# A change to a kernel

A Trainium2 kernel in raw Bass. Each change is traced through the code before it is run; then its result is given, and at the end why.

## The inputs

From the reference program:

~~~python
kernel_name = 'mk_prb_d1_jaxref_r8_4c99b2'
~~~

The reference program's inputs, by name, type and shape:

~~~text
L0_attn_x: float32 [8, 512, 128]
L0_attn_ln_w: float32 [128]
L0_attn_ln_b: float32 [128]
L0_attn_uv_w: float32 [640, 128]
L0_attn_uv_b: float32 [640]
L0_attn_gamma: float32 [2, 128]
L0_attn_beta: float32 [2, 128]
L0_attn_w: float32 [127]
L0_attn_o_w: float32 [128, 256]
L0_attn_o_b: float32 [128]
L0_ffn_W_router: float32 [128, 8]
L0_ffn_W_up: float32 [8, 128, 512]
L0_ffn_W_down: float32 [8, 512, 128]
L0_ffn_W_sh_up: float32 [128, 512]
L0_ffn_W_sh_down: float32 [512, 128]
~~~

## The kernel

This version passes the check below. Parts that the changes do not touch are left out, as marked.

~~~python
from contextlib import ExitStack
import numpy as np
import concourse.bass as bass
from concourse import mybir
from concourse.bass import ds
F32 = mybir.dt.float32
F32R = mybir.dt.float32r
I32 = mybir.dt.int32
ALU = mybir.AluOpType
ACT = mybir.ActivationFunctionType
AX = mybir.AxisListType
P = 128
B, T, D = 8, 512, 128
NT = B * T // P
TB = T // P
EU = 256
S = 128
HALF = S // 2
NE, H, TOPK = 8, 512, 2
HC = H // P
WREL = 127
EPS = 1e-5
START = 1
SLOT_TILES = TOPK * NT + NE
X0, ROW_W = 2, D + 4
SENT_W = D + 2
FIRST = 4
ROUNDS = 1 + NE
SPARE = 1 + TOPK * NT * P
RESULT_ROWS = SPARE + SLOT_TILES * P + NT * P
# ... lines 31 to 44 stand in the diff
    part = np.arange(HALF, dtype=np.float32) / np.float32(HALF)
    inv = np.power(10000.0, part.astype(np.float64)).astype(np.float32)
    angle = (np.arange(T, dtype=np.float32)[None, :] * inv[:, None]).astype(np.float64)
    c[:, C_COS:C_COS + T] = np.concatenate([np.cos(angle), np.cos(angle)])
    c[:, C_SIN:C_SIN + T] = np.concatenate([-np.sin(angle), np.sin(angle)])
    return c
def build(nc, x, ln_w, ln_b, uv_w, uv_b, gamma, beta, w, o_w, o_b,
          w_router, w_up, w_down, w_sh_up, w_sh_down, consts, out):
    x_v = x.rearrange("b (t p) d -> p (b t) d", p=P)
# ... lines 54 to 60 stand in the diff
        def sb(name, shape, dt=F32):
            return ctx.enter_context(nc.sbuf_tensor(name, shape, dt))
        def bank(name):
            return ctx.enter_context(nc.psum_tensor(name, [P, 512], F32))
        def sem(name):
            return ctx.enter_context(nc.semaphore(name))
        uvw_hi, uvw_lo = sb("uvw_hi", [P, UVC], F32R), sb("uvw_lo", [P, UVC], F32R)
# ... lines 68 to 72 left out
        x_all = sb("x_all", [P, NT, D])
        xs2 = sb("xs2", [P, TB, D])
# ... lines 75 to 80 left out
        cos_sin = sb("cos_sin", [P, 2, T])
        base_qk = sb("base_qk", [P, 2, 2, T])
        bias_t = sb("bias_t", [P, BIAS_W])
        cst = sb("cst", [P, C_COS])
# ... lines 85 to 91 stand in the diff
            n = int(np.prod(shape))
            v = work[:, at:at + n]
            names = "abcd"[:len(shape)]
            return v.rearrange(f"p ({' '.join(names)}) -> p {' '.join(names)}", **dict(zip(names, shape)))
        xs1 = cut(0, (NT, ROW_W))
# ... lines 97 to 100 left out
        stage = cut(N_ROWS + 6656, (2, H))
        early = wdn[:, :, :, :].rearrange("p e c d -> p (e c d)")
        def early_cut(at, shape):
            n = int(np.prod(shape))
            names = "abcd"[:len(shape)]
            return early[:, at:at + n].rearrange(f"p ({' '.join(names)}) -> p {' '.join(names)}", **dict(zip(names, shape)))
        others, first, second, chosen, prod, place = [early_cut(k * NT * NE, (NT, NE)) for k in range(6)]
        best = early_cut(1536, (TOPK, NT))
# ... lines 109 to 115 stand in the diff
        spare_g = g[:, :, :].rearrange("p t d -> p (t d)")
        uvt_v, lnb_bc = spare_g[:, 0:EU], spare_g[:, EU:EU + P]
        hid, hid_t = cut(9344, (2, H)), cut(10368, (2, H))
        slot_y = cut(11392, (4, D))
        sx_hi, sx_lo = sb("sx_hi", [P, 2 * P], F32R), sb("sx_lo", [P, 2 * P], F32R)
        half = [w[:, :, :].rearrange("p e h -> p (e h)").bitcast(F32).rearrange("p (b k t d) -> p b k t d", b=B // 2, k=TOPK, t=TB)
                for w in (wup_hi, wup_lo)]
        picked = [half[b * 2 // B][:, b % (B // 2)] for b in range(B)]
        slot_x = sb("slot_x", [P, 2, 2, ROW_W])
# ... lines 125 to 131 stand in the diff
        uvb_c, uvbias = sb("uvb_c", [P, 4]), sb("uvbias", [P, 4])
        vb_bc = sb("vb_bc", [P, EU])
        gam, gam_sw = sb("gam", [P, 2]), sb("gam_sw", [P, 2])
        bet, bet_sw = sb("bet", [P, 2]), sb("bet_sw", [P, 2])
        wr = sb("wr", [P, NE])
# ... lines 137 to 147 left out
        banks = [bank(f"bank{i}") for i in range(8)]
        ld = {n: sem(f"ld_{n}") for n in
              ("ident", "cst", "lnw", "lnb", "lnb_c", "cols", "turn_cols", "wr", "ob", "wide", "cos_sin", "uv", "ow", "x0", "x1", "x2", "x3", "w", "dist", "bias")}
        ld_w = [sem(f"ld_w{i}") for i in range(ROUNDS)]
        ld_wdn = sem("ld_wdn")
# ... lines 153 to 160 stand in the diff
        w_hi_made, w_lo_made = sem("w_hi_made"), sem("w_lo_made")
        var_made, inv_made = sem("var_made"), sem("inv_made")
        stat_chain, route_chain = sem("stat_chain"), sem("route_chain")
        rx_copied, logits_made, probs_made = (
# ... lines 165 to 171 stand in the diff
        base_made, rot1_made, rot2_made, qk_made, qk_hi_made, qk_lo_made = (
            sem("base_made"), sem("rot1_made"), sem("rot2_made"), sem("qk_made"), sem("qk_hi_made"), sem("qk_lo_made"))
        kern_biased, kern_made, av_done = sem("kern_biased"), sem("kern_made"), sem("av_done")
        g_made = sem("g_made")
        sh_relu, sh_made, shdn_done = sem("sh_relu"), sem("sh_made"), sem("shdn_done")
        ld_shdn = sem("ld_shdn")
# ... lines 178 to 192 left out
            if r == 0:
                return (shup_hi if hi else shup_lo)[:, :].rearrange(chunks, c=HC)
            return (wup_hi if hi else wup_lo)[:, r - 1, :].rearrange(chunks, c=HC)
# ... lines 196 to 219 stand in the diff
        def ring(name, b):
            return banks[AT[name, b] % 4]
        def ready(name, b):
            return AT[name, b] + 1
        P_AV, P_OUT, P_ROUTE = banks[4:6], banks[6], banks[7]
        P_SX, P_UP, P_HT, P_Y = (banks[0], banks[7]), banks[1:3], banks[3:5], banks[5:7]
# ... lines 226 to 253 left out
        def fetch(eng, b, k):
            eng.dma_start(picked[b][:, k], results_v[:, k, b * TB:(b + 1) * TB, :]).then_inc(fetched[b], 16)
        @block.sync
# ... lines 257 to 273 stand in the diff
            sp.dma_start(shdn[:, :, :], w_sh_down.rearrange("(c p) d -> p c d", p=P)).then_inc(ld_shdn, 16)
            def load_up(r):
                if r >= 2:
                    sp.wait_ge(w_lo_made, r - 1)
                sp.dma_start(stage[:, r % 2, :], w_up[r - 1]).then_inc(ld_w[r], 16)
# ... lines 279 to 304 left out
            for b in range(B):
                sp.wait_ge(sum_made, b + 1)
                if b == LAST:
                    sp.wait_ge(mixed, START + B)
                sp.dma_start(out_v[:, b * TB:(b + 1) * TB, :], x_all[:, b * TB:(b + 1) * TB, :]).then_inc(stored, 16)
            sp.wait_ge(stored, B * 16)
        @block.scalar
# ... lines 312 to 355 stand in the diff
            def routing_copied(g):
                act.wait_ge(ring_ready, ready("rt", g))
                if g >= 2:
                    act.wait_ge(logits_made, g - 1)
                act.copy(route_xt[g % 2].rearrange("p t d -> p (t d)"), ring("rt", g)[:, :]).then_inc(rx_copied, 1)
            def routing_probs():
                act.wait_ge(logits_made, B)
                act.activation(probs[:, :, :].rearrange("p t e -> p (t e)"), P_ROUTE[:, 0:NT * NE], ACT.Sigmoid)\
                   .then_inc(probs_made, 1)
# ... lines 365 to 369 left out
            def first_rows_hi(b):
                act.copy(x1_hi[:, :], of_ring("x1", b)).then_inc(x1_hi_made, 1)
# ... lines 372 to 382 left out
            def v_silu(b):
                for n in range(2):
                    act.wait_ge(v_biased, START + b * 2 + (n + 1))
                    act.wait_ge(av_done, START + b * TB)
                    part = vf[:, 2 * n:2 * n + 2, :].rearrange("p t e -> p (t e)")
                    act.activation(v[:, 2 * n:2 * n + 2, :].rearrange("p t e -> p (t e)"), part, ACT.Silu).then_inc(v_made, 1)
            def u_silu(b):
                act.wait_ge(g_made, START + b * 2)
                for n in range(2):
                    act.activation(ut[:, n, :], of_ring(f"u{n}", b), ACT.Silu, bias=uvbias[:, n:n + 1])\
                       .then_inc(ut_made, 1)
            def shared_relu(b, c):
                product = of_ring(f"sh{c}", b)
                act.wait_ge(shdn_done, START + b * HC + (c - 1) if c >= 2 else START + b * HC)
                act.activation(sh[:, c % 2, :], product, ACT.Relu).then_inc(sh_relu, 1)
            def shared_square(b, c):
                act.wait_ge(sh_relu, START + b * HC + (c + 1))
                act.activation(sh[:, c % 2, :], sh[:, c % 2, :], ACT.Square).then_inc(sh_made, 1)
            def output_out(b):
                act.wait_ge(out_acc, START + b + 1)
                if b >= 1:
# ... lines 404 to 466 stand in the diff
            act.wait_ge(mixed, START + LAST)
            act.wait_ge(w_lo_made, ROUNDS)
            def step(s, j, _):
# ... lines 470 to 490 left out
        def _(dve):
            for s in (qk_made, qk_lo_made, mixed, g_made, kern_biased, x2_lo_made, x1_lo_made, v_biased, rot2_made):
                dve.sem_inc(s, START)
            count = {}
            def link(chain, ins):
                count[chain.name] = count.get(chain.name, 0) + 1
# ... lines 497 to 503 stand in the diff
                dve.wait_ge(ld[f"x{c}"], 16)
                for k in range(a, z):
                    count[stat_chain.name] = count.get(stat_chain.name, 0) + 1
                    dve.bn_stats(st[:, k, :], x_all[:, k, :]).then_inc(stat_chain, 1)
            def variances(tiles):
                dve.wait_ge(stat_chain, count[stat_chain.name])
                mean, apart, var = mean_s[:, tiles], mean_d[:, tiles], var_s[:, tiles]
                dve.tensor_tensor(mean, st[:, tiles, 1], st[:, tiles, 4], ALU.add)
                dve.tensor_tensor(apart, st[:, tiles, 1], st[:, tiles, 4], ALU.subtract)
                link(stat_chain, dve.tensor_tensor(var, st[:, tiles, 2], st[:, tiles, 5], ALU.add))
                dve.tensor_scalar(neg_mean[:, tiles], mean, -0.5, None, ALU.mult)
# ... lines 515 to 537 stand in the diff
                last.then_inc(xs2_made, 1)
            def second_rows_lo(b):
                dve.wait_ge(x2_hi_made, b + 1)
                dve.tensor_tensor(x2_lo[:, :], ring("x2", b)[:, :], x2_hi[:, :].bitcast(F32), ALU.subtract).then_inc(x2_lo_made, 1)
            def first_rows_lo(b):
                dve.wait_ge(x1_hi_made, b + 1)
                dve.tensor_tensor(x1_lo[:, :], ring("x1", b)[:, :], x1_hi[:, :].bitcast(F32), ALU.subtract).then_inc(x1_lo_made, 1)
# ... lines 545 to 553 left out
            def routing_first():
                dve.wait_ge(probs_made, 1)
                dve.wait_ge(ld["dist"], 16)
                select(0, first, probs[:, :, :])
            def routing_second():
                link(route_chain, dve.scalar_tensor_tensor(others.rearrange(flat), first.rearrange(flat), -2.0,
                                                           probs[:, :, :].rearrange(flat), ALU.mult, ALU.add))
                select(1, second, others)
                dve.tensor_tensor(chosen.rearrange(flat), first.rearrange(flat), second.rearrange(flat), ALU.add)\
                   .then_inc(chosen_made, 1)
# ... lines 564 to 612 left out
            def rotate_sum(b):
                dve.wait_ge(rot1_made, b + 1)
                dve.wait_ge(rot2_made, START + b + 1)
                dve.tensor_tensor(rot1, rot1, rot2, ALU.add).then_inc(qk_made, 1)
# ... lines 617 to 620 left out
            def v_bias(b):
                dve.wait_ge(v_made, START + b * 2)
                for n in range(2):
                    dve.wait_ge(ring_ready, ready(f"v{n}", b))
                    dve.tensor_tensor(vf[:, 2 * n:2 * n + 2, :], ring(f"v{n}", b)[:, :].rearrange("p (t e) -> p t e", t=2),
                                      vb_bc[:, :].unsqueeze(1).broadcast_to([P, 2, EU]), ALU.add).then_inc(v_biased, 1)
# ... lines 627 to 650 left out
            def weights_lo(r):
                dve.wait_ge(w_hi_made, r + 1)
                dve.tensor_tensor(part_of("lo", r), staged(r), part_of("hi", r).bitcast(F32), ALU.subtract).then_inc(w_lo_made, 1)
            def combine(b):
                rows = x_all[:, b * TB:(b + 1) * TB, :]
                dve.wait_ge(fetched[b], TOPK * 16)
                dve.tensor_tensor(rows, rows, picked[b][:, 0], ALU.add).then_inc(half_sum, 1)
                dve.wait_ge(half_sum, b + 1)
                dve.tensor_tensor(rows, rows, picked[b][:, 1], ALU.add).then_inc(sum_made, 1)
# ... lines 660 to 718 stand in the diff
            dve.tensor_tensor(uv_lnb[:, 0:2, :], uv_raw[:, 0:2, :], by_lnb, ALU.mult).then_inc(uvb_parts, 1)
# ... lines 720 to 748 stand in the diff
            mix(LAST - 1)
            dve.wait_ge(w_lo_made, ROUNDS)
# ... lines 751 to 780 left out
            gate(LAST)
            for b in (3, 4, 5, 6, LAST):
                combine(b)
# ... lines 784 to 811 stand in the diff
            for t in range(NT):
                for k in range(TOPK):
                    at = slice(k * 2, k * 2 + SENT_W)
# ... lines 815 to 827 left out
        def _(pe):
# ... lines 829 to 838 left out
            for c in range(2):
                last = pe.transpose(banks[5][:, c * P:(c + 1) * P], uv_raw[:, 4 + c, :], ident)
            last.then_inc(uv_turned, 1)
            def output_weights():
                pe.wait_ge(ld["ow"], 16)
                pe.wait_ge(uvw_made, 1)
                for c in range(2):
                    last = pe.transpose(banks[5][:, c * P:(c + 1) * P], ow_raw[:, c, :], ident)
                last.then_inc(ow_turned, 1)
# ... lines 848 to 860 stand in the diff
                    n = (g * TB + t) * NE
                    last = pe.matmul(P_ROUTE[:, n:n + NE], route_xt[g % 2][:, t, :], wr[:, :], start=True, stop=True)
                last.then_inc(logits_made, 1)
# ... lines 864 to 872 left out
            def ring_free(name, b):
                if AT[name, b] >= 4:
                    by, of = RING[AT[name, b] - 4]
                    if by == "rt":
                        pe.wait_ge(rx_copied, of + 1)
                    else:
# ... lines 879 to 885 stand in the diff
                last.then_inc(ring_ready, 1)
            def uv_part(name, b, at):
                ring_free(name, b)
                product(ring(name, b)[:, :], uvw_hi[:, at:at + P], uvw_lo[:, at:at + P], x2_hi[:, :], x2_lo[:, :])\
                    .then_inc(ring_ready, 1)
            def v_part(b, n):
                ring_free(f"v{n}", b)
                for t in range(2):
                    rows = slice((2 * n + t) * P, (2 * n + t + 1) * P)
                    last = product(ring(f"v{n}", b)[:, t * EU:(t + 1) * EU], x2_hi[:, rows], x2_lo[:, rows],
                                   uvw_hi[:, EU:2 * EU], uvw_lo[:, EU:2 * EU])
                last.then_inc(ring_ready, 1)
            def shared_up(b, c):
                ring_free(f"sh{c}", b)
                product(ring(f"sh{c}", b)[:, :], shup_hi[:, c * P:(c + 1) * P], shup_lo[:, c * P:(c + 1) * P],
                        x1_hi[:, :], x1_lo[:, :]).then_inc(ring_ready, 1)
# ... lines 902 to 909 left out
            def values(b, j):
                pe.wait_ge(kern_made, b * TB + (j + 1))
                if j == 0:
                    pe.wait_ge(v_made, START + b * 2 + 2)
                    pe.wait_ge(g_made, START + b * 2)
                for e in range(2):
                    last = pe.matmul(P_AV[e][:, :], v[:, j, e * P:(e + 1) * P], kern[:, j, :], start=(j == 0), stop=(j == TB - 1))
                last.then_inc(av_done, 1)
            def output(b):
                for e in range(2):
                    pe.wait_ge(g_made, START + b * 2 + (e + 1))
                    last = pe.matmul(P_OUT[:, :], ow[:, e * D:(e + 1) * D], g[:, e, :], start=False, stop=(e == 1))
                last.then_inc(out_acc, 1)
            def output_turned(b):
                pe.wait_ge(out_t_made, START + b + 1)
                ring_free("fin", b)
# ... lines 926 to 961 stand in the diff
                scores(b, 1)
# ... lines 963 to 1020 stand in the diff
            pe.wait_ge(mixed, START + LAST)
            pe.wait_ge(ld_wdn, 16 * (NE // 2))
# ... lines 1023 to 1031 left out
            def step(s, j, experts):
# ... lines 1033 to 1040 left out
                if n.exists():
# ... lines 1042 to 1044 left out
                    for c in range(HC):
                        last = pe.transpose(P_HT[h][:, c * P:(c + 1) * P], hid[:, h, c * P:(c + 1) * P], ident)
# ... lines 1047 to 1092 left out
~~~

## The check

Each version is built for the chip and then run in the instruction-level simulator with its race detector on. The run must end, and the outputs must be finite and agree with the reference within bounds. A version can fail by a data race, a semaphore race, a deadlock, NaN or inf, wrong values, a read of memory that it has not written, or a refusal by the build. The simulator fills memory that was never written with NaN and refuses most reads of bytes that still belong to an earlier tile.

## Change 1, to the kernel above

~~~diff
--- before.py
+++ after.py
@@ -31,14 +31,13 @@
 BIAS_W = T + (TB - 1) * P
 UVC = 768
 BASE, BSW = 512, 640
-C_ID, C_LT, C_REV, C_ORDER, C_ROW = 0, 128, 256, 384, 392
+C_ID, C_LT, C_ORDER, C_ROW = 0, 128, 256, 264
 C_COS = C_ROW + SLOT_TILES
 C_SIN = C_COS + T
 C_W = C_SIN + T
 def shape_constants():
     c = np.zeros((P, C_W), np.float32)
     c[:, C_ID:C_ID + P] = np.eye(P)
-    c[:, C_REV:C_REV + P] = np.eye(P)[::-1]
     c[:, C_LT:C_LT + P] = np.triu(np.ones((P, P)), 1)
     c[:, C_ORDER:C_ORDER + NE] = NE - np.arange(NE)
     c[:, C_ROW:C_ROW + SLOT_TILES] = SPARE + np.arange(P)[:, None] + P * np.arange(SLOT_TILES)[None, :]
@@ -54,7 +53,7 @@
     out_v = out.rearrange("b (t p) d -> p (b t) d", p=P)
     slots_in = nc.dram_tensor("slots_in", (SLOT_TILES * P, ROW_W), F32).ap()
     results = nc.dram_tensor("results", (RESULT_ROWS, D), F32).ap()
-    by_distance = nc.dram_tensor("by_distance", (1, 2 * T), F32).ap()
+    by_distance = nc.dram_tensor("by_distance", (P, 2 * T), F32).ap()
     slots_in_v = slots_in.rearrange("(s p) d -> p s d", p=P)
     results_v = results[1:SPARE].rearrange("(k n p) d -> p k n d", k=TOPK, p=P)
     with ExitStack() as ctx:
@@ -85,7 +84,7 @@
         ident, below = cst[:, C_ID:C_ID + P], cst[:, C_LT:C_LT + P]
         ones = sb("ones", [P, P])
         zeros = sb("zeros", [P, ROW_W])
-        w_sb = sb("w_sb", [1, WREL])
+        w_sb = sb("w_sb", [P, WREL])
         N_ROWS = NT * ROW_W
         work = sb("work", [P, N_ROWS + 7680])
         def cut(at, shape):
@@ -109,7 +108,7 @@
         after = early_cut(1600, (SLOT_TILES, NE))
         sums = early_cut(2176, (2, 16 + NT, NE))
         route_xt = early_cut(2944, (TB, D)), early_cut(3456, (TB, D))
-        dist_row = early[0:1, 0:2 * T]
+        dist_row = early[:, 0:2 * T]
         st = early_cut(1024, (NT, 6))
         uv_raw, ow_raw = early_cut(2944, (6, P)), early_cut(2944 + 768, (2, P))
         lnb_row, uv_lnb = early_cut(1216, (P,)), early_cut(2176, (4, P))
@@ -125,7 +124,8 @@
         row_sum, spare_row = sb("row_sum", [P, 8, 2]), sb("spare_row", [P, 2])
         dest = sb("dest", [P, 8], I32)
         mean_s, mean_d, var_s = sb("mean_s", [P, NT]), sb("mean_d", [P, NT]), sb("var_s", [P, NT])
-        neg_mean, minus_half = sb("neg_mean", [P, NT]), sb("minus_half", [P, 2, NT])
+        neg_mean, minus_half = sb("neg_mean", [P, NT]), sb("minus_half", [P, NT])
+        shift, var_eps = sb("shift", [P, NT]), sb("var_eps", [P, NT])
         inv, per_var = sb("inv", [P, 2, NT]), sb("per_var", [P, NT])
         inv1, inv2 = inv[:, 0], inv[:, 1]
         lnw_c, lnb_c, ob_c = sb("lnw_c", [P, 1]), sb("lnb_c", [P, 1]), sb("ob_c", [P, 1])
@@ -153,8 +153,7 @@
         zero_filled = sem("zero_filled")
         tokens_sent = [sem(f"tokens_sent{k}") for k in range(TOPK)]
         zeros_set = sem("zeros_set")
-        pads_set, dist_made, bias_turned = sem("pads_set"), sem("dist_made"), sem("bias_turned")
-        bias_kept = sem("bias_kept")
+        pads_set, dist_made = sem("pads_set"), sem("dist_made")
         uv_turned, uv_copied, uv_bias_mm = sem("uv_turned"), sem("uv_copied"), sem("uv_bias_mm")
         vb_made, lnb_made, uvb_parts, uvb_made = sem("vb_made"), sem("lnb_made"), sem("uvb_parts"), sem("uvb_made")
         uvw_made, ow_turned, ow_made, silu_loaded = sem("uvw_made"), sem("ow_turned"), sem("ow_made"), sem("silu_loaded")
@@ -165,7 +164,7 @@
             sem("rx_copied"), sem("logits_made"), sem("probs_made"))
         chosen_made, counted = sem("chosen_made"), sem("counted")
         slots_made, routed = sem("slots_made"), sem("routed")
-        xs2_made, xs1_made = sem("xs2_made"), sem("xs1_made")
+        xs2_made, xs1_made, xs1_act, shift_made = sem("xs2_made"), sem("xs1_made"), sem("xs1_act"), sem("shift_made")
         ring_ready = sem("ring_ready")
         x2_hi_made, x2_lo_made, x1_hi_made, x1_lo_made = sem("x2_hi_made"), sem("x2_lo_made"), sem("x1_hi_made"), sem("x1_lo_made")
         silu_b_made, ut_made, v_biased, v_made = sem("silu_b_made"), sem("ut_made"), sem("v_biased"), sem("v_made")
@@ -196,24 +195,21 @@
         def staged(r):
             return stage[:, r % 2, :].rearrange("p (c d) -> p c d", c=HC)
         LAST = B - 1
-        RING = [("x2", 0), ("base", 0), ("bsw", 0), ("x1", 0), ("rt", 0)]
+        RING = [("x1", 0), ("x2", 0), ("base", 0), ("bsw", 0), ("rt", 0)]
         for b in range(B):
-            up, gates = [("sh0", b), ("sh1", b)], [("u0", b), ("u1", b)]
-            RING += [("v0", b), ("v1", b)] + (up + gates if b > 0 else gates + up)
-            RING += [("rt", 4)] if b == 1 else []
-            RING += [("qk0", b), ("qk1", b)]
-            RING += [("rt", 5)] if b == 1 else []
-            RING += [("qk2", b), ("qk3", b)]
-            RING += [("sh2", b), ("sh3", b)]
-            RING += [("rt", 1)] if b == 0 else []
+            values, up, gates, rt = [("v0", b), ("v1", b)], [("sh0", b), ("sh1", b)], [("u0", b), ("u1", b)], [("rt", g) for g in range(B)]
+            if b == 0:
+                RING += gates + up + values
+            elif b == 1:
+                RING += values + [rt[5]] + up + [rt[6]] + gates + [rt[7]]
+            else:
+                RING += values + up + gates
+            RING += [("qk0", b), ("qk1", b), ("qk2", b), ("qk3", b), ("sh2", b), ("sh3", b)]
             RING += [("fin", b - 1)] if 0 < b < LAST else []
-            if b < B - 1:
-                RING += [("x2", b + 1)]
-                RING += [("rt", 6)] if b == 1 else []
-                RING += [("base", b + 1), ("bsw", b + 1)]
-                RING += [("rt", 2)] if b == 0 else [("rt", 7)] if b == 1 else []
-                RING += [("x1", b + 1)]
-                RING += [("rt", 3)] if b == 0 else []
+            if b == 0:
+                RING += [rt[1], ("x2", 1), rt[2], ("base", 1), ("bsw", 1), rt[3], ("x1", 1), rt[4]]
+            elif b < LAST:
+                RING += [("x2", b + 1), ("base", b + 1), ("bsw", b + 1), ("x1", b + 1)]
             if b >= LAST - 1:
                 RING += [("fin", b)]
         AT = {slot: n for n, slot in enumerate(RING)}
@@ -257,17 +253,24 @@
         def _(sp):
             def load_rows(c, a, z):
                 sp.dma_start(x_all[:, a:z, :], x_v[:, a:z, :]).then_inc(ld[f"x{c}"], 16)
-            sp.dma_start(w_sb[:, :], w.rearrange("(a n) -> a n", a=1)).then_inc(ld["w"], 16)
+            def cols(dst, src):
+                sp.dma_start(dst, src, allow_slow_non_contiguous=True).then_inc(ld["cols"], 16)
+            sp.dma_start(w_sb[:, :], w.rearrange("(a n) -> a n", a=1).broadcast_to([P, WREL])).then_inc(ld["w"], 16)
             load_rows(0, 0, FIRST)
-            load_rows(1, FIRST, 12)
             for dst, dst_sw, src in ((gam, gam_sw, gamma), (bet, bet_sw, beta)):
                 for to, of in ((dst[:, :], src), (dst_sw[0:HALF, :], src[:, HALF:S]), (dst_sw[HALF:S, :], src[:, 0:HALF])):
                     sp.dma_start(to, of.rearrange("a s -> s a"), allow_slow_non_contiguous=True).then_inc(ld["turn_cols"], 16)
+            load_rows(1, FIRST, 12)
+            cols(uvb_c[:, 0:2], uv_b[0:EU].rearrange("(a p) -> p a", p=P))
+            cols(uvb_c[:, 2:3], uv_b[2 * EU:2 * EU + S].rearrange("(p a) -> p a", a=1))
+            cols(uvb_c[0:HALF, 3:4], uv_b[2 * EU + HALF:2 * EU + S].rearrange("(p a) -> p a", a=1))
+            cols(uvb_c[HALF:S, 3:4], uv_b[2 * EU:2 * EU + HALF].rearrange("(p a) -> p a", a=1))
+            sp.dma_start(cos_sin[:, :, :], consts[:, C_COS:C_W].rearrange("p (a t) -> p a t", a=2)).then_inc(ld["cos_sin"], 16)
             sp.dma_start(vb_bc[:, :], uv_b[EU:2 * EU].rearrange("(a e) -> a e", a=1).broadcast_to([P, EU])).then_inc(ld["wide"], 16)
+            load_rows(2, 12, 20)
             sp.wait_ge(ld["dist"], 16)
-            sp.dma_start(bias_t[:, :], bass.AP(by_distance.tensor, by_distance.offset, [[1, P], [1, BIAS_W]])).then_inc(ld["bias"], 16)
-            sp.dma_start(cos_sin[:, :, :], consts[:, C_COS:C_W].rearrange("p (a t) -> p a t", a=2)).then_inc(ld["cos_sin"], 16)
-            load_rows(2, 12, 20)
+            shifted = bass.AP(by_distance.tensor, by_distance.offset + P - 1, [[2 * T - 1, P], [1, BIAS_W]])
+            sp.dma_start(bias_t[:, :], shifted).then_inc(ld["bias"], 16)
             sp.dma_start(wr[:, :], w_router, allow_slow_non_contiguous=True).then_inc(ld["wr"], 16)
             load_rows(3, 20, NT)
             sp.dma_start(ob_c[:, :], o_b.rearrange("(p a) -> p a", a=1), allow_slow_non_contiguous=True).then_inc(ld["ob"], 16)
@@ -312,44 +315,39 @@
         def _(act):
             for s in (base_made, out_t_made, sh_relu, sh_made, silu_b_made, ut_made, v_made):
                 act.sem_inc(s, START)
-            def cols(dst, src):
-                act.dma_start(dst, src, allow_slow_non_contiguous=True).then_inc(ld["cols"], 16)
             act.dma_start(ident, consts[:, C_ID:C_ID + P]).then_inc(ld["ident"], 16)
             act.dma_start(uv_raw[:, 0:5, :], uv_w.rearrange("(c p) h -> p c h", p=P)).then_inc(ld["uv"], 16)
             act.dma_start(uv_raw[0:HALF, 5, :], uv_w[2 * EU + HALF:2 * EU + S]).then_inc(ld["uv"], 16)
             act.dma_start(uv_raw[HALF:S, 5, :], uv_w[2 * EU:2 * EU + HALF]).then_inc(ld["uv"], 16)
+            act.dma_start(stage[:, 0, :], w_sh_up).then_inc(ld_w[0], 16)
             as_col = "(p a) -> p a"
             act.dma_start(lnw_c[:, :], ln_w.rearrange(as_col, a=1), allow_slow_non_contiguous=True).then_inc(ld["lnw"], 16)
-            act.dma_start(lnb_row, ln_b.rearrange("(a h) -> a h", a=1).broadcast_to([P, D])).then_inc(ld["lnb"], 16)
-            cols(uvb_c[:, 0:2], uv_b[0:EU].rearrange("(a p) -> p a", p=P))
-            cols(uvb_c[:, 2:3], uv_b[2 * EU:2 * EU + S].rearrange(as_col, a=1))
-            cols(uvb_c[0:HALF, 3:4], uv_b[2 * EU + HALF:2 * EU + S].rearrange(as_col, a=1))
-            cols(uvb_c[HALF:S, 3:4], uv_b[2 * EU:2 * EU + HALF].rearrange(as_col, a=1))
             act.wait_ge(dist_made, 1)
             act.dma_start(by_distance, dist_row[:, :]).then_inc(ld["dist"], 16)
+            act.dma_start(lnb_row, ln_b.rearrange("(a h) -> a h", a=1).broadcast_to([P, D])).then_inc(ld["lnb"], 16)
             act.dma_start(lnb_c[:, :], ln_b.rearrange(as_col, a=1), allow_slow_non_contiguous=True).then_inc(ld["lnb_c"], 16)
             act.dma_start(ow_raw, o_w.rearrange("p (c e) -> p c e", c=2)).then_inc(ld["ow"], 16)
-            act.dma_start(stage[:, 0, :], w_sh_up).then_inc(ld_w[0], 16)
             act.dma_start(cst[:, C_LT:C_COS], consts[:, C_LT:C_COS]).then_inc(ld["cst"], 16)
             act.wait_ge(zeros_set, 1)
             act.activation(silu_b[:, 0, 0:1], zeros[:, 0:1], ACT.Silu).then_inc(silu_loaded, 1)
             def turned_weights():
                 act.wait_ge(uv_turned, 1)
                 act.wait_ge(ld["lnw"], 16)
+                act.activation(uvw_hi[:, 512:UVC], banks[5][:, 0:UVC - 512], ACT.Copy, scale=lnw_c[:, :]).then_inc(uv_copied, 1)
                 act.activation(uvw_hi[:, 0:512], banks[4][:, :], ACT.Copy, scale=lnw_c[:, :]).then_inc(uv_copied, 1)
-                act.activation(uvw_hi[:, 512:UVC], banks[5][:, 0:UVC - 512], ACT.Copy, scale=lnw_c[:, :]).then_inc(uv_copied, 1)
             def value_weights():
-                act.wait_ge(uvw_made, 1)
+                act.wait_ge(uvw_made, 2)
                 act.copy(uvt_v, banks[4][:, EU:2 * EU])
                 act.wait_ge(ld["lnb_c"], 16)
                 act.copy(lnb_bc, lnb_c[:, :].broadcast_to([P, P])).then_inc(lnb_made, 1)
             def output_weights():
                 act.wait_ge(ow_turned, 1)
                 act.copy(ow[:, :], banks[5][:, 0:2 * D]).then_inc(ow_made, 1)
-            def score_bias_kept():
-                act.wait_ge(bias_turned, 2)
-                for n in range(2):
-                    act.copy(bias_t[:, n * (BIAS_W // 2):(n + 1) * (BIAS_W // 2)], banks[4 + n][:, 0:BIAS_W // 2]).then_inc(bias_kept, 1)
+            def norm(g):
+                act.wait_ge(shift_made, {1: 1, 2: 2, 3: 2, 4: 2}.get(g, 3))
+                for t in range(g * TB, g * TB + TB):
+                    last = act.activation(xs1[:, t, X0:X0 + D], x_all[:, t, :], ACT.Identity, bias=shift[:, t:t + 1], scale=inv1[:, t:t + 1])
+                last.then_inc(xs1_act, 1)
             def weights_hi(r):
                 act.wait_ge(ld_w[r], 16)
                 act.copy(part_of("hi", r), staged(r)).then_inc(w_hi_made, 1)
@@ -404,63 +402,64 @@
                     act.wait_ge(ring_ready, ready("fin", b - 1))
                 act.activation(out_t, P_OUT[:, :], ACT.Identity, bias=ob_c[:, :]).then_inc(out_t_made, 1)
             def turn(b, first, last, route):
-                if first:
-                    u_silu(b)
                 act.wait_ge(qk_made, START + b + 1)
                 act.copy(qk_hi[:, :, :].rearrange("p a t -> p (a t)"),
                          rot1.rearrange("p a t -> p (a t)")).then_inc(qk_hi_made, 1)
-                if first:
-                    v_silu(b)
-                    shared_relu(b, 0)
-                    shared_relu(b, 1)
-                else:
-                    shared_relu(b, 0)
-                    shared_relu(b, 1)
-                    v_silu(b)
+                if route == 1:
+                    routing_copied(5)
+                shared_relu(b, 0)
+                shared_relu(b, 1)
+                if route == 1:
+                    routing_copied(6)
+                v_silu(b)
+                if not first:
                     u_silu(b)
+                if route == 1:
+                    routing_copied(7)
                 shared_square(b, 0)
                 shared_square(b, 1)
-                if route == 1:
-                    routing_copied(4)
                 if 0 < b < LAST:
                     output_out(b - 1)
                 if route == 1:
-                    routing_copied(5)
-                if 4 <= route < LAST:
-                    weights_hi(3 * route - 11)
-                    weights_hi(3 * route - 10)
-                    if route < LAST - 1:
-                        weights_hi(3 * route - 9)
+                    routing_probs()
+                if 3 <= route < LAST:
+                    weights_hi(2 * route - 5)
+                    weights_hi(2 * route - 4)
                 shared_relu(b, 2)
                 shared_relu(b, 3)
+                if route == 0:
+                    norm(1)
+                    norm(2)
+                    routing_copied(1)
                 if not last:
                     second_rows_hi(b + 1)
-                if route == 0:
-                    routing_copied(1)
                 shared_square(b, 2)
                 shared_square(b, 3)
-                if route == 1:
-                    routing_copied(6)
+                if route == 0:
+                    norm(3)
+                    norm(4)
+                    routing_copied(2)
                 if not last:
                     base_silu(b + 1)
+                    if route == 0:
+                        routing_copied(3)
                     first_rows_hi(b + 1)
                 if route == 0:
-                    routing_copied(2)
-                    routing_copied(3)
-                if route == 1:
-                    routing_copied(7)
-                    routing_probs()
+                    routing_copied(4)
+                    norm(5)
+                    norm(6)
+                    norm(7)
             turned_weights()
+            first_rows_hi(0)
             second_rows_hi(0)
+            weights_hi(0)
             value_weights()
-            output_weights()
             act.wait_ge(uvb_made, 1)
             act.wait_ge(ld["turn_cols"], 6 * 16)
             base_silu(0)
-            first_rows_hi(0)
-            weights_hi(0)
-            score_bias_kept()
             routing_copied(0)
+            u_silu(0)
+            output_weights()
             act.wait_ge(ld["ob"], 16)
             sequence_turns(act, turn)
             output_out(LAST - 1)
@@ -497,7 +496,7 @@
                 ins.then_inc(chain, 1)
                 dve.wait_ge(chain, count[chain.name])
             dve.memset(zeros[:, :], 0.0).then_inc(zeros_set, 1)
-            dve.memset(minus_half[:, :, :], -0.5).then_inc(pads_set, 1)
+            dve.memset(minus_half[:, :], -0.5).then_inc(pads_set, 1)
             dve.memset(ones[:, :], 1.0)
             dve.memset(ends[:, :, :], 0.0)
             def statistics(c, a, z):
@@ -515,23 +514,26 @@
                 dve.tensor_scalar(var, var, 1.0 / D, None, ALU.mult)
                 link(stat_chain, dve.tensor_tensor(apart, apart, apart, ALU.mult))
                 link(stat_chain, dve.scalar_tensor_tensor(var, apart, 0.25, var, ALU.mult, ALU.add))
-                link(stat_chain, dve.tensor_scalar(inv1[:, tiles], var, EPS, None, ALU.add))
-                link(stat_chain, dve.reciprocal(per_var[:, tiles], inv1[:, tiles]))
+                link(var_made, dve.tensor_scalar(var_eps[:, tiles], var, EPS, None, ALU.add))
+                link(stat_chain, dve.reciprocal(per_var[:, tiles], var_eps[:, tiles]))
                 link(stat_chain, dve.tensor_tensor(inv2[:, tiles], var, per_var[:, tiles], ALU.mult))
+                count[var_made.name] += 1
                 dve.tensor_scalar(inv2[:, tiles], inv2[:, tiles], EPS, None, ALU.add).then_inc(var_made, 1)
             statistics(0, 0, FIRST)
             variances(slice(0, FIRST))
             def first_norm(b):
-                dve.wait_ge(inv_made, (1, 2, 3, 3, 3, 5, 5, 5)[b])
+                dve.wait_ge(inv_made, 1)
                 for t in range(b * TB, b * TB + TB):
                     last = dve.tensor_scalar(xs1[:, t, X0:X0 + D], x_all[:, t, :], neg_mean[:, t:t + 1], inv1[:, t:t + 1],
                                              ALU.add, ALU.mult)
                 last.then_inc(xs1_made, 1)
             def second_norm(b, first=False):
-                if not first:
+                if first:
+                    dve.wait_ge(xs1_made, 1)
+                else:
                     dve.wait_ge(ring_ready, ready("x2", b - 1))
-                dve.wait_ge(xs1_made, b + 1)
-                dve.wait_ge(inv_made, (1, 2, 4, 4, 4, 6, 6, 6)[b])
+                    dve.wait_ge(xs1_act, b)
+                dve.wait_ge(inv_made, (2, 4, 7, 7, 7, 8, 8, 8)[b])
                 for t in range(TB):
                     n = b * TB + t
                     last = dve.tensor_scalar(xs2[:, t, :], xs1[:, n, X0:X0 + D], inv2[:, n:n + 1], None, ALU.mult)
@@ -660,59 +662,58 @@
             def turn(b, first, last, route):
                 if 0 < b < LAST:
                     gate(b - 1)
-                if not first:
-                    rotate_sum(b)
-                    v_bias(b)
+                v_bias(b)
                 qk_split(b)
                 if route == 0:
-                    variances(slice(FIRST, 20))
-                    dve.wait_ge(bias_kept, 2)
-                if route == 1:
-                    first_norm(5)
+                    statistics(2, 12, 20)
+                    dve.wait_ge(ld["bias"], 16)
                 kernel_square(b, 0)
                 kernel_square(b, 1)
                 if route == 0:
-                    first_norm(1)
-                if not last:
+                    variances(slice(FIRST, 20))
+                elif not last:
                     second_norm(b + 1)
                 kernel_square(b, 2)
                 kernel_square(b, 3)
                 if route == 0:
-                    first_norm(2)
-                    first_norm(3)
+                    second_norm(1)
                     statistics(3, 20, NT)
                 if route == 1:
-                    first_norm(6)
-                    first_norm(7)
+                    routing_first()
                 if route == 2:
-                    routing_first()
+                    routing_counts()
                 if route == 3:
-                    routing_counts()
-                if route == 4:
                     routing_owners()
-                if 4 <= route < LAST:
-                    weights_lo(3 * route - 11)
+                if 3 <= route < LAST:
+                    weights_lo(2 * route - 5)
                 if not last:
                     second_rows_lo(b + 1)
                 if 0 < b < LAST:
                     mix(b - 1)
                 if route == 0:
                     variances(slice(20, NT))
-                    first_norm(4)
+                if route == 1:
+                    routing_second()
                 if route == 2:
-                    routing_second()
-                if route == 3:
                     routing_tiles()
                     routing_slots()
-                if 4 <= route < LAST:
-                    weights_lo(3 * route - 10)
-                    if route < LAST - 1:
-                        weights_lo(3 * route - 9)
+                if 3 <= route < LAST:
+                    weights_lo(2 * route - 4)
                 if not last:
                     rotate_base(b + 1)
                     first_rows_lo(b + 1)
-                if route == 2:
+                    rotate_sum(b + 1)
+                if route == 1:
                     routing_weights()
+            first_norm(0)
+            second_norm(0, True)
+            dve.wait_ge(uv_copied, 1)
+            dve.scalar_tensor_tensor(uvw_lo[:, 512:UVC], banks[5][:, 0:UVC - 512], lnw_c[:, :], uvw_hi[:, 512:UVC].bitcast(F32),
+                                     ALU.mult, ALU.subtract).then_inc(uvw_made, 1)
+            second_rows_lo(0)
+            dve.wait_ge(uv_copied, 2)
+            dve.scalar_tensor_tensor(uvw_lo[:, 0:512], banks[4][:, :], lnw_c[:, :], uvw_hi[:, 0:512].bitcast(F32),
+                                     ALU.mult, ALU.subtract).then_inc(uvw_made, 1)
             dve.wait_ge(ld["uv"], 3 * 16)
             dve.wait_ge(ld["lnb"], 16)
             by_lnb = lnb_row.unsqueeze(1).broadcast_to([P, 2, P])
@@ -720,29 +721,19 @@
             dve.tensor_tensor(uv_lnb[:, 2:4, :], uv_raw[:, 4:6, :], by_lnb, ALU.mult).then_inc(uvb_parts, 1)
             dve.wait_ge(uvb_parts, 2)
             dve.tensor_reduce(uvbias[:, :], uv_lnb, AX.X, ALU.add).then_inc(uvb_parts, 1)
-            first_norm(0)
-            second_norm(0, True)
             dve.wait_ge(ld["cols"], 4 * 16)
             dve.wait_ge(uvb_parts, 3)
             dve.tensor_tensor(uvbias[:, :], uvbias[:, :], uvb_c[:, :], ALU.add).then_inc(uvb_made, 1)
-            dve.wait_ge(uv_copied, 2)
-            dve.scalar_tensor_tensor(uvw_lo[:, 512:UVC], banks[5][:, 0:UVC - 512], lnw_c[:, :], uvw_hi[:, 512:UVC].bitcast(F32),
-                                     ALU.mult, ALU.subtract)
-            dve.scalar_tensor_tensor(uvw_lo[:, 0:512], banks[4][:, :], lnw_c[:, :], uvw_hi[:, 0:512].bitcast(F32),
-                                     ALU.mult, ALU.subtract).then_inc(uvw_made, 1)
-            second_rows_lo(0)
+            first_rows_lo(0)
+            weights_lo(0)
             statistics(1, FIRST, 12)
-            statistics(2, 12, 20)
             dve.wait_ge(uv_bias_mm, 1)
             dve.wait_ge(ld["wide"], 16)
             dve.tensor_tensor(vb_bc[:, :], banks[6][:, 0:EU], vb_bc[:, :], ALU.add).then_inc(vb_made, 1)
-            dve.wait_ge(vb_made, 1)
-            v_bias(0)
             dve.wait_ge(ld["cos_sin"], 16)
             rotate_base(0)
             rotate_sum(0)
-            first_rows_lo(0)
-            weights_lo(0)
+            dve.wait_ge(vb_made, 1)
             dve.wait_ge(ld["cst"], 16)
             sequence_turns(dve, turn)
             gate(LAST - 1)
@@ -784,28 +775,39 @@
             mix(LAST)
         @block.gpsimd
         def _(pool):
-            def root(part, tiles):
-                pool.tensor_tensor(inv[:, part, tiles], inv[:, part, tiles], minus_half[:, part, tiles], ALU.pow).then_inc(inv_made, 1)
+            def root(to, of, tiles):
+                pool.tensor_tensor(to[:, tiles], of[:, tiles], minus_half[:, tiles], ALU.pow).then_inc(inv_made, 1)
+            def mean_shift(tiles, done):
+                pool.wait_ge(inv_made, done)
+                pool.tensor_tensor(shift[:, tiles], neg_mean[:, tiles], inv1[:, tiles], ALU.mult).then_inc(shift_made, 1)
             def turned(n):
-                end = w_sb[0:1, n - 1:n]
+                end = w_sb[:, n - 1:n]
                 return bass.AP(end.tensor, end.offset, [list(end.ap[0]), [-1, n]])
             pool.wait_ge(ld["w"], 16)
             top = T - (WREL + 1) // 2 + 1
-            pool.tensor_copy(dist_row[:, 0:top], w_sb[:, WREL - 1:WREL].broadcast_to([1, top]))
+            pool.tensor_copy(dist_row[:, 0:top], w_sb[:, WREL - 1:WREL].broadcast_to([P, top]))
             pool.tensor_copy(dist_row[:, top:top + WREL - 1], turned(WREL - 1))
             pool.tensor_copy(dist_row[:, top + WREL - 1:top + 2 * WREL - 1], turned(WREL))
             low = top + 2 * WREL - 1
-            pool.tensor_copy(dist_row[:, low:2 * T], w_sb[:, 0:1].broadcast_to([1, 2 * T - low])).then_inc(dist_made, 1)
+            pool.tensor_copy(dist_row[:, low:2 * T], w_sb[:, 0:1].broadcast_to([P, 2 * T - low])).then_inc(dist_made, 1)
             pool.wait_ge(pads_set, 1)
             pool.wait_ge(var_made, 1)
-            root(slice(0, 2), slice(0, FIRST))
+            root(inv1, var_eps, slice(0, FIRST))
             pool.wait_ge(var_made, 2)
-            root(slice(0, 2), slice(FIRST, 8))
-            root(0, slice(8, 20))
-            root(1, slice(8, 20))
+            root(inv2, inv2, slice(0, FIRST))
             pool.wait_ge(var_made, 3)
-            root(0, slice(20, NT))
-            root(1, slice(20, NT))
+            root(inv1, var_eps, slice(FIRST, 8))
+            mean_shift(slice(FIRST, 8), 3)
+            pool.wait_ge(var_made, 4)
+            root(inv2, inv2, slice(FIRST, 8))
+            root(inv1, var_eps, slice(8, 20))
+            mean_shift(slice(8, 20), 5)
+            pool.wait_ge(var_made, 5)
+            root(inv1, var_eps, slice(20, NT))
+            mean_shift(slice(20, NT), 6)
+            root(inv2, inv2, slice(8, 20))
+            pool.wait_ge(var_made, 6)
+            root(inv2, inv2, slice(20, NT))
             pool.wait_ge(zero_filled, 16)
             pool.wait_ge(slots_made, 1)
             pool.sem_inc(sending, 1)
@@ -848,13 +850,6 @@
             def value_bias():
                 pe.wait_ge(lnb_made, 1)
                 pe.matmul(banks[6][:, 0:EU], lnb_bc, uvt_v, start=True, stop=True).then_inc(uv_bias_mm, 1)
-            def score_bias():
-                pe.wait_ge(ld["cst"], 16)
-                pe.wait_ge(ld["bias"], 16)
-                pe.wait_ge(ow_made, 1)
-                for n in range(2):
-                    pe.matmul(banks[4 + n][:, 0:BIAS_W // 2], cst[:, C_REV:C_REV + P],
-                              bias_t[:, n * (BIAS_W // 2):(n + 1) * (BIAS_W // 2)], start=True, stop=True).then_inc(bias_turned, 1)
             def routing_logits(g):
                 pe.wait_ge(rx_copied, g + 1)
                 for t in range(TB):
@@ -879,7 +874,8 @@
                         read, per, nth = READ[by]
                         pe.wait_ge(read, START + of * per + nth)
             def turned(name, b, made, row):
-                pe.wait_ge(made, b + 1)
+                sem, n = made
+                pe.wait_ge(sem, n)
                 ring_free(name, b)
                 for t in range(TB):
                     last = pe.transpose(ring(name, b)[:, t * P:(t + 1) * P], row(t), ident)
@@ -926,36 +922,50 @@
                 for t in range(TB):
                     last = pe.transpose(ring("fin", b)[:, t * P:(t + 1) * P], out_t[:, t * P:(t + 1) * P], ident)
                 last.then_inc(ring_ready, 1)
+            def rows_made(g):
+                return (xs1_act, g) if g > 0 else (xs1_made, 1)
             def routing_turned(g):
-                turned("rt", g, xs1_made, lambda t: xs1[:, g * TB + t, X0:X0 + D])
+                turned("rt", g, rows_made(g), lambda t: xs1[:, g * TB + t, X0:X0 + D])
             def second_rows_turned(b):
-                turned("x2", b, xs2_made, lambda t: xs2[:, t, :])
+                turned("x2", b, (xs2_made, b + 1), lambda t: xs2[:, t, :])
             def first_rows_turned(b):
-                turned("x1", b, xs1_made, lambda t: xs1[:, b * TB + t, X0:X0 + D])
+                turned("x1", b, rows_made(b), lambda t: xs1[:, b * TB + t, X0:X0 + D])
             def base_part(b):
                 pe.wait_ge(x2_lo_made, START + b + 1)
                 uv_part("base", b, BASE)
                 uv_part("bsw", b, BSW)
             def turn(b, first, last, route):
+                def gates():
+                    uv_part("u0", b, 0)
+                    uv_part("u1", b, P)
+                def first_up():
+                    pe.wait_ge(x1_lo_made, START + b + 1)
+                    if first:
+                        pe.wait_ge(w_lo_made, 1)
+                    shared_up(b, 0)
+                    if route == 1:
+                        routing_turned(6)
+                    shared_up(b, 1)
+                if first:
+                    gates()
+                    first_up()
                 v_part(b, 0)
                 v_part(b, 1)
                 if first:
-                    uv_part("u0", b, 0)
-                    uv_part("u1", b, P)
+                    output_weights()
+                    pe.wait_ge(ld["wr"], 16)
                     routing_logits(0)
-                pe.wait_ge(x1_lo_made, START + b + 1)
-                if first:
-                    pe.wait_ge(w_lo_made, 1)
-                shared_up(b, 0)
-                shared_up(b, 1)
+                if route == 1:
+                    routing_logits(4)
+                    routing_turned(5)
                 if not first:
-                    uv_part("u0", b, 0)
-                    uv_part("u1", b, P)
+                    first_up()
+                    gates()
                 if route == 1:
-                    routing_logits(2)
-                    routing_logits(3)
-                    routing_turned(4)
-                if route == 3:
+                    routing_logits(5)
+                    routing_turned(7)
+                    routing_logits(6)
+                if route == 2:
                     routing_counted()
                 pe.wait_ge(qk_lo_made, START + b + 1)
                 scores(b, 0)
@@ -963,58 +973,55 @@
                 if 0 < b < LAST:
                     output(b - 1)
                 if route == 1:
-                    routing_turned(5)
+                    routing_logits(7)
                 scores(b, 2)
                 scores(b, 3)
-                if route == 1:
-                    routing_logits(4)
                 shared_up(b, 2)
                 shared_up(b, 3)
-                if route == 0:
+                if first:
                     pe.wait_ge(ld_shdn, 16)
-                    routing_turned(1)
-                if route == 1:
-                    routing_logits(5)
                 pe.wait_ge(out_t_made, START + b)
                 shared_down(b, 0)
                 shared_down(b, 1)
                 if 0 < b < LAST:
                     output_turned(b - 1)
+                if first:
+                    pe.wait_ge(ow_made, 1)
                 values(b, 0)
+                if route == 0:
+                    routing_turned(1)
+                    values(b, 1)
                 if not last:
                     second_rows_turned(b + 1)
                 if route == 0:
                     routing_logits(1)
-                if route == 1:
-                    routing_turned(6)
-                values(b, 1)
+                    routing_turned(2)
+                    values(b, 2)
+                else:
+                    values(b, 1)
                 if not last:
                     base_part(b + 1)
                 if route == 0:
-                    routing_turned(2)
-                if route == 1:
-                    routing_turned(7)
+                    routing_turned(3)
                 if not last:
                     first_rows_turned(b + 1)
                 if route == 0:
-                    routing_turned(3)
-                values(b, 2)
-                if route == 1:
-                    routing_logits(6)
+                    routing_logits(2)
+                    routing_turned(4)
+                else:
+                    values(b, 2)
                 values(b, 3)
-                if route == 1:
-                    routing_logits(7)
+                if route == 0:
+                    routing_logits(3)
                 shared_down(b, 2)
                 shared_down(b, 3)
+            first_rows_turned(0)
             second_rows_turned(0)
             pe.wait_ge(uvw_made, 1)
             base_part(0)
-            first_rows_turned(0)
-            output_weights()
+            routing_turned(0)
+            pe.wait_ge(uvw_made, 2)
             value_bias()
-            pe.wait_ge(ld["wr"], 16)
-            score_bias()
-            routing_turned(0)
             sequence_turns(pe, turn)
             output(LAST - 1)
             output_turned(LAST - 1)
~~~

### Trace

1. The hunks in order:
 - The constants drop C_REV: C_ORDER is 256, C_ROW 264.
 - `by_distance`, `w_sb` and `dist_row` grow to P rows.
 - `minus_half` shrinks; `shift` and `var_eps` are new.
 - The semaphores `bias_turned` and `bias_kept` go; `xs1_act` and `shift_made` come.
 - RING is reordered.
 - sync: loads move, and `bias_t` is read through a skewed pattern.
 - ScalarE: `cols` leaves, `uv_copied` order swaps, `norm(g)` comes in, turn is reordered.
 - VectorE: `variances`, norm waits and turn are reordered, and `uvw_made` now reaches 2.
 - Pool: `root` and `mean_shift`.
 - TensorE: `score_bias` goes, `turned` takes a pair, prologue and turn are reordered.

2. Does the skewed bias load give the reversed matrix? Offset 127, partition step 1023: partition p, column c reads flat p·1024 + (127 − p) + c, which is row p, distance 127 − p + c. BIAS_W is 512 + 3·128 = 896, so the largest column is 127 + 895 = 1022 < 1024. Row 127 starts at column 0. In bounds, and equal to the old reversal. `sp.wait_ge(ld["dist"], 16)` orders the DRAM read, and VectorE now waits on `ld["bias"]` before `kernel_square`.

3. Do the early buffers collide? `dist_row` takes columns 0..1023, `st` 1024..1215, `lnb_row` 1216..1343. They are disjoint. `routing_first` waits `ld["dist"]` before writing `first`. `route_xt[0]` (2944..3455) covers `uv_raw`; ScalarE passes `uvb_made` before `routing_copied(0)`, and the `uv_raw` products precede it. `route_xt[1]` covers `ow_raw`, and ScalarE passes `ow_turned` before the turns. Closed.

4. Are the statistics counts right? Each `variances` gives `var_made` two steps: 1, 2; then 3, 4; then 5, 6. The link waits 1, 3, 5 because `count[var_made.name] += 1` follows it. `inv_made`: 1 inv1[0:4], 2 inv2[0:4], 3 inv1[4:8], 4 inv2[4:8], 5 inv1[8:20], 6 inv1[20:], 7 inv2[8:20], 8 inv2[20:]. `second_norm` waits (2,4,7,7,7,8,8,8): b=1 uses tiles 4..7, b=2 tiles 8..11, b=5 tiles 20..23; each is covered. `mean_shift` waits 3, 5 and 6, each its own inv1 root. `norm(g)` waits shift 1 for tiles 4..7, 2 for tiles 8..19, 3 beyond. Each covers its tiles.

5. Do banks 4, 5 and 6 survive the prologue? ScalarE copies bank 5 first (`uv_copied` 1), then bank 4 (2). VectorE reads bank 5 after 1, giving `uvw_made` 1, and bank 4 after 2. `value_weights` waits 2 before reading bank 4. `output_weights` on TensorE rewrites bank 5 after `uvw_made` 1, when both readers are done. `values(0, 0)` is preceded by `pe.wait_ge(ow_made, 1)`. Bank 6 is read by VectorE before `vb_made`, whose wait precedes the turns and so `qk_lo_made`, which TensorE awaits before `shared_down`. Closed.

6. Ring slots, first trips. RING: 0 x1, 1 x2, 2 base, 3 bsw, 4 rt0, 5 u0, 6 u1, 7 sh0, 8 sh1, 9 v0, 10 v1, 11..14 qk, 15 sh2, 16 sh3, 17 rt1, 18 x2(1), 19 rt2, 20 base(1), 21 bsw(1), 22 rt3, 23 x1(1), 24 rt4. TensorE issues `first_rows_turned(0)`, `second_rows_turned(0)`, base, bsw, `routing_turned(0)`, gates, sh0, sh1, v0, v1, scores, sh2, sh3, rt1, x2, rt2, base, bsw, rt3, x1, rt4. Identical.
 - Could `output_weights` deadlock? v0(0) at 9 needs u0's reader, and ScalarE has `u_silu(0)` before `output_weights()`. sh1 at 8 needs rt0's copy, which comes earlier still. No cycle.

7. Ring slots of block 1. `values + [rt[5]] + up + [rt[6]] + gates + [rt[7]]` gives 25 v0, 26 v1, 27 rt5, 28 sh0, 29 sh1, 30 rt6, 31 u0, 32 u1, 33 rt7. TensorE's turn with route 1 issues v0, v1, `routing_logits(4)`, rt5, then `first_up()`:
 - `shared_up(b, 0)`
 - `if route == 1: routing_turned(6)`
 - `shared_up(b, 1)`
 That is sh0, rt6, sh1, where the table has sh0, sh1, rt6. Does a count or a bank suffer? The banks come from AT: sh1 is 29 % 4 = bank 1, rt6 is 30 % 4 = bank 2. `ring_ready` counts issues: sh0 brings 29, rt6 brings 30, sh1 brings 31. But `ready("sh1", 1)` is 30.

8. Who uses that count? In ScalarE's turn the sequence is `routing_copied(5)`, `shared_relu(b, 0)`, `shared_relu(b, 1)`, `routing_copied(6)`. By the stated definitions `of_ring` obtains the product for slot sh1; its body is left out, but `ready` makes the awaited value 30. rt6's last transpose raises it to 30, so ScalarE may read bank 1 while sh1's matmuls, next on TensorE, are writing it.
 - Does another wait hold the relu? `shdn_done` START + 4 concerns block 0's `shared_down`, already issued; `sh_relu` is ScalarE's own. Neither depends on sh1.
 - Does another wait hold sh1? `ring_free` at 29 waits for v0(1)'s `v_biased`; it does not involve the relu.
 So the bank 1 write and read are unordered. The Trainium skill's PSUM page says TensorE writing and ScalarE reading one bank and quadrant together raises `PSUM_COLLISION`, with wrong data.

9. Does a hang come first? rt6 needs `xs1_act` 6, given by `norm(6)` at ScalarE's turn 0 end, and v1(1)'s bias, given by VectorE. `routing_logits(4)` needs `routing_copied(4)`, in ScalarE's turn 0. `routing_copied(6)` waits for 31, met by sh1. All these proceed. `sequence_turns` is left out; the b == 1 entries of RING, the only place rt5 to rt7 appear, match route 1 at block 1.

10. Other blocks: from b = 2 the order v, sh, u, qk, sh2, sh3, fin, x2, base, bsw, x1 matches RING. In block 1 after sh1, gates, rt7, qk also match.

11. Forecast: the statistics, bias and prologue paths hold. The one fault is the swapped pair at slots 29 and 30, present on every schedule of block 1: `shared_relu(1, 1)` is released by rt6's increment while sh1 is still to be written in bank 1. The detector should report a data race before values are compared.

Verdict before the run: it fails with a data race (chance of passing: 4 in 100).

### Result

The version failed with a data race.

~~~text
PsumBankConflict: PSUM bank conflict (core 0): Activation READ(bank1) and the earlier PE WRITE(bank1) both use PSUM bank 1, partitions 0-31, and nothing orders them: the earlier instruction is PE instruction #157 and engine Activation is only synchronized with PE instructions through #154.
Prior Instruction I-2382 :  PE Matmult out=[dt.float32@bank1_set:[[512, 128], [1, 512]]] in=[dt.float32r@x1_hi_set:[[512, 128], [1, 512]], dt.float32r@shup_hi_set+128:[[512, 128], [1, 128]]] start_tensor_calc=False stop_tensor_calc=True tile_size=(128, 128) tile_position=(0, 0)  update:S[ring_ready]++1
Current Instruction I-328 : ACT Activation wait:S[shdn_done]>=5 out=[dt.float32@work_set+9856:[[11904, 128], [1, 512]]] in=[dt.float32@bank1_set:[[512, 128], [1, 512]], 0, 1, 0] func=ActivationFunctionType.Relu  update:S[sh_relu]++1
~~~

## Trying a fix

Steps 7 and 8 found this fault. PE #157, reading shup_hi+128 into bank1, is sh1's matmul; the Activation waiting shdn_done>=5 is shared_relu(1, 1), synchronized only through #154, likely rt6's last transpose. TensorE must issue sh1 before rt6, as RING and ScalarE already do.

~~~diff
--- before.py
+++ after.py
@@ -944,7 +944,7 @@
                         pe.wait_ge(w_lo_made, 1)
                     shared_up(b, 0)
+                    shared_up(b, 1)
                     if route == 1:
                         routing_turned(6)
-                    shared_up(b, 1)
                 if first:
                     gates()
~~~

Issue order becomes sh0, sh1, rt6, so ring_ready 30 is sh1's increment and 31 is rt6's, matching RING. sh1 needs only v0(1)'s bias and rt6 only v1(1)'s bias and norm(6), so no cycle arises; u0 still follows rt5's copy. Counts and space totals are unchanged. The remaining risk is a second fault in the reordered routing or in left-out lines, hidden by this race; the printed waits suggest none. Chance of passing: 90 in 100.

The patched version passed the check.

The run confirms that the patch cures the race in the simulator; it was not run on a chip. It gives up the change's place for rt6 between sh0 and sh1. "must issue sh1 before rt6" is too strong: `RING` could list rt6 between them instead. "sh1 needs only v0(1)'s bias" omits `pe.wait_ge(x1_lo_made, START + b + 1)`, passed before sh0.

## Why change 1 failed

The rule comes from the code: `ready` turns a slot's place in `RING` into a count, and that count names the slot's product only if TensorE issues in table order. Before the change nothing was issued between sh0 and sh1, in the table or on TensorE.

On a chip the Relu can read before the product exists, and an overlapping access to the bank gives wrong data.

The trace in hindsight. The forecast was right, and by the real cause. Steps 7 and 8 decided it, and both hold. Step 8 rested on the left-out body of `of_ring`, and step 9 on the left-out `sequence_turns` for placing route 1 at block 1; the message fits both. Step 3 is inexact: `uv_raw` runs from 2944 to 3711, so `route_xt[0]` covers only its first four parts and `route_xt[1]` its last two; the wait for `uvb_made` that the step names orders those as well. The patched version keeps the rest of the change, so its pass settles for the simulator the doubts about the skewed bias load, the `inv_made` counts and the bank 5 reuse.

To carry over. When products share one completion counter and each wait is derived from a slot table, compare the producer's issue order with the table entry by entry, including a call inserted between two products that used to be adjacent.
